# A change to a kernel

A Trainium2 kernel in raw Bass. Each change is traced through the code before it is run; then its result is given, and at the end why.

## The inputs

From the reference program:

~~~python
kernel_name = 'mk_gnn_preln_d2_gnn_r8_868b84'
~~~

The reference program's inputs, by name, type and shape:

~~~text
x: float32 [10000, 64]
src: int32 [160000]
dst: int32 [160000]
edge_attr_64: float32 [160000, 64]
L0_gnn_encW: float32 [64, 64]
L0_gnn_encb: float32 [64]
L0_gnn_eencW: float32 [64, 64]
L0_gnn_eencb: float32 [64]
L0_gnn_convW1: float32 [4, 64, 128]
L0_gnn_convb1: float32 [4, 128]
L0_gnn_convLnG: float32 [4, 128]
L0_gnn_convLnB: float32 [4, 128]
L0_gnn_convW2: float32 [4, 128, 64]
L0_gnn_convb2: float32 [4, 64]
L0_gnn_t: float32 [4]
L0_gnn_normG: float32 [4, 64]
L0_gnn_normB: float32 [4, 64]
L0_gnn_linW: float32 [64, 64]
L0_gnn_linb: float32 [64]
L1_gnn_WQ: float32 [64, 64]
L1_gnn_bQ: float32 [64]
L1_gnn_WK: float32 [64, 64]
L1_gnn_bK: float32 [64]
L1_gnn_WE: float32 [64, 64]
L1_gnn_bE: float32 [64]
L1_gnn_WV: float32 [64, 64]
L1_gnn_bV: float32 [64]
~~~

## The kernel

This version passes the check below. Parts that the changes do not touch are left out, as marked.

~~~python
from contextlib import ExitStack
import concourse.bass as bass
from concourse import mybir
N, E, D = 10000, 160000, 64
L, H = 4, 8
P = 128
EP = E // P
T = 25
NCH = EP // T
NPAIR = NCH // 2
NP = 125
NJ = N // NP
G = 8
NG = NJ // G
NGP = NG // 2
W = T + 1
WM = T + 2
HB = 128
HR = -(-N // HB)
BIG = 1.0e30
EPS, LN_EPS = 1e-7, 1e-5
C = 2
GATH = 16 * T
NGATH = 16 * G
INV_SQRT_HD = (D // H) ** -0.5
F32, I32, BF16 = mybir.dt.float32, mybir.dt.int32, mybir.dt.bfloat16
ALU, ACT, AX = mybir.AluOpType, mybir.ActivationFunctionType, mybir.AxisListType
def gnn_kernel(nc, a, out):
    ctx = ExitStack()
    with ctx:
        def sb(name, shape, dt=F32):
            return ctx.enter_context(nc.sbuf_tensor(name, shape, dt))
        def sem(name):
            return ctx.enter_context(nc.semaphore(name))
        def dram(name, shape, dt=F32):
            return nc.dram_tensor(name, shape, dt, kind="Internal").ap()
        def flat(t):
            return t[:, :, :].rearrange("p a b -> p (a b)")
        def groups(t, c):
            return t.rearrange("p (g c) -> p g c", c=c)
        xtab = dram("xtab", (N, D))
# ... lines 42 to 56 left out
        encw = sb("encw", [D + 1, D])
        linw = sb("linw", [D + 1, D])
        kvqw = sb("kvqw", [D + 1, 3 * D])
        w1 = sb("w1", [D + 1, L * 2 * D])
        w1m = sb("w1m", [D + 1, L])
        w2 = sb("w2", [2 * D, L * D])
        b2 = sb("b2", [1, L * D])
        lng = sb("lng", [2 * D, L])
        lnb = sb("lnb", [2 * D, L])
        tcol = sb("tcol", [P, L])
        ng = sb("ng", [NP, L * D])
        nb = sb("nb", [NP, L * D])
        ones1 = sb("ones1", [1, P])
        epscol = sb("epscol", [P, 1])
        attr = [sb(f"attr{s}", [D + 1, T * P]) for s in range(2)]
        idx = [sb(f"idx{s}", [P, T], I32) for s in range(2)]
        kvg = [sb(f"kvg{s}", [P, T, 2 * D]) for s in range(2)]
        rows = [sb(f"rows{s}", [P, T, 2 * D]) for s in range(2)]
        zbuf = sb("zbuf", [P, D, T])
# ... lines 76 to 109 left out
        nd = [kvg[s][0:NP, 0:G, :] for s in range(2)]
        xold = [groups(flat(rows[s])[0:NP, 0:G * D], D) for s in range(2)]
        xnew = [groups(flat(rows[s])[0:NP, G * D:2 * G * D], D) for s in range(2)]
        kvq = [groups(flat(rows[s])[0:NP, 2 * G * D:5 * G * D], 3 * D) for s in range(2)]
        recd = groups(flat(zbuf)[0:NP, 0:G * D], D)
        h0 = groups(flat(zbuf)[0:NP, G * D:2 * G * D], D)
        h0T = sb("h0T", [D + 1, G * P])
        sqb = groups(flat(mbuf[0])[0:NP, 0:2 * G * D], 2 * D)
        hn = groups(flat(mbuf[1])[0:NP, 0:2 * G * D], 2 * D)
        hrT = flat(wbuf)[:, 0:G * P]
        lnx = groups(flat(dscan)[0:NP, 0:G * D], D)
        lnsq = groups(flat(dscan)[0:NP, G * D:2 * G * D], D)
        ss, std, rstd = (sb(n, [NP, G]) for n in ("ss", "std", "rstd"))
        mu, ss2, std2, rstd2 = (sb(n, [NP, G]) for n in ("mu", "ss2", "std2", "rstd2"))
        PS = ctx.enter_context(nc.psum_tensor("PS", [P, 4096], F32))
        ea = [PS[:, s * 2048:s * 2048 + T * D].rearrange("p (t c) -> p t c", c=D) for s in range(2)]
        psT = PS[0:D, 0:G * P].rearrange("p (g c) -> p g c", c=P)
        psH = PS[0:NP, 1024:2048].rearrange("p (g c) -> p g c", c=2 * D)
        psN = PS[:, 2048:3072].rearrange("p (g c) -> p g c", c=P)
        psX = PS[0:NP, 3072:3072 + G * D].rearrange("p (g c) -> p g c", c=D)
# ... lines 130 to 172 left out
        x3 = x_res[:, :].rearrange("p (j c) -> p j c", c=D)
# ... lines 174 to 176 left out
        dp_in, zero_done, onehots, hist, passT, offs = (sem(n) for n in "dp_in zero_done onehots hist passT offs".split())
# ... lines 178 to 181 left out
        ea_done, z_done, m_done, l_done, flag_done = (sem(n) for n in "ea_done z_done m_done l_done flag_done".split())
        s_done, w_done, hadd_done, hred_done, hmax_done, cs_done = (
            sem(n) for n in "s_done w_done hadd_done hred_done hmax_done cs_done".split())
        er_done, fr_done, e_done, f_done = (sem(n) for n in "er_done fr_done e_done f_done".split())
        me_done, d_done, n_done, cd_done, cn_done, rows_done = (
            sem(n) for n in "me_done d_done n_done cd_done cn_done rows_done".split())
        reset_done = sem("reset_done")
        tail_done, br_pe, br_dve, br_act = (sem(n) for n in "tail_done br_pe br_dve br_act".split())
        head_in, head_out = sem("head_in"), sem("head_out")
        nidx_in = [sem(f"nidx_in{s}") for s in range(2)]
        nd_in = [sem(f"nd_in{s}") for s in range(2)]
        xold_in = [sem(f"xold_in{s}") for s in range(2)]
        xnew_out = [sem(f"xnew_out{s}") for s in range(2)]
        rec_done, agg_done, h0_done, h0T_done, h0c_done, hw1_done, sq_done, ss_done, std_done, rstd_done = (
            sem(n) for n in "rec_done agg_done h0_done h0T_done h0c_done hw1_done sq_done ss_done std_done rstd_done".split())
        hn_done, hnT_done, hr_done, hw2_done, xadd_done = (
            sem(n) for n in "hn_done hnT_done hr_done hw2_done xadd_done".split())
        ln_dve, ln_std, aff_done, xnew_done = (sem(n) for n in "ln_dve ln_std aff_done xnew_done".split())
        p_ln, p_std, p_h, p_hT, p_hc, p_x, p_new = (
            sem(n) for n in "p_ln p_std p_h p_hT p_hc p_x p_new".split())
        p_out = [sem(f"p_out{s}") for s in range(2)]
        q_in = [sem(f"q_in{s}") for s in range(2)]
        q_free = sem("q_free")
        q_out = [sem(f"q_out{s}") for s in range(2)]
# ... lines 206 to 210 left out
        keep_done, qv_done, qsc_done, qc_done, kq_done, sr_done, c1_done, c2_done, ex_done, msg_done, ssc_done, sc_done, ro_done = (
            sem(n) for n in ("keep_done qv_done qsc_done qc_done kq_done sr_done c1_done c2_done ex_done msg_done "
                             "ssc_done sc_done ro_done").split())
# ... lines 214 to 218 left out
        o_done = sem("o_done")
        LNK = 7
        BRK = 13
        NW = 20
        block = ctx.enter_context(nc.Block())
        held = {e: sem(f"held_{e}") for e in ("sp", "pool", "act", "pe", "dve")}
        def hold(eng, name):
            eng.sem_inc(held[name], 1)
        @block.sync
        def _(sp):
            sp.dma_start(dst_i, dst_v).then_inc(dst_in, 16)
            sp.dma_start(x_res[:, :], x_v.rearrange("p j c -> p (j c)")).then_inc(x_in, 16)
            loads = [
# ... lines 232 to 235 left out
                (kvqw[0:D, 0:D], a["WK"]), (kvqw[D:D + 1, 0:D], a["bK"].unsqueeze(0)),
                (kvqw[0:D, D:2 * D], a["WV"]), (kvqw[D:D + 1, D:2 * D], a["bV"].unsqueeze(0)),
                (kvqw[0:D, 2 * D:3 * D], a["WQ"]), (kvqw[D:D + 1, 2 * D:3 * D], a["bQ"].unsqueeze(0)),
                (w1[0:D, :].rearrange("k (l n) -> k l n", l=L), a["convW1"].rearrange("l k n -> k l n")),
                (w1[D:D + 1, :], a["convb1"].rearrange("l n -> (l n)").unsqueeze(0)),
                (w2[:, :].rearrange("k (l n) -> k l n", l=L), a["convW2"].rearrange("l k n -> k l n")),
                (b2[:, :], a["convb2"].rearrange("l n -> (l n)").unsqueeze(0)),
                (lng[:, :], a["convLnG_T"]), (lnb[:, :], a["convLnB_T"]),
            ]
            assert len(loads) == NW
            for dst, src in loads:
                sp.dma_start(dst, src).then_inc(w_in, 16)
            sp.dma_start(tcol[:, :], a["t"].partition_broadcast(P)).then_inc(w_in, 16)
            for dst, src in ((ng, a["normG"]), (nb, a["normB"])):
                sp.dma_start(dst[:, 0:(L - 1) * D], src[1:L, :].rearrange("l c -> (l c)").partition_broadcast(NP)).then_inc(w_in, 16)
                sp.dma_start(dst[:, (L - 1) * D:], src[0, :].partition_broadcast(NP)).then_inc(w_in, 16)
            sp.wait_ge(dve_pro, 1)
            sp.dma_start(dprev[1:P, :], dst_v[0:P - 1, EP - 1:EP], allow_slow_non_contiguous=True).then_inc(dp_in, 16)
            sp.wait_ge(dve_pro, 2)
            sp.dma_start(ndrows[E:E + 1, :], nrow).then_inc(const_out, 16)
# ... lines 256 to 259 left out
            with sp.Fori(0, NGP) as i:
                for s in range(2):
                    q = sp.snap(i * 2 + s)
                    sp.wait_ge(p_new, q + 1)
                    sp.dma_start(xtab_v[:, bass.ds(q * G, G), :], xnew[s]).then_inc(p_out[s], 16)
            sp.wait_ge(dve_pro, 5)
            sp.dma_start(cnttab, cntbuf).then_inc(cnt_out, 16)
# ... lines 267 to 271 left out
            sp.wait_ge(tab_out, 32)
            def load_chunk(c, g, u, s):
                sp.wait_ge(ea_done, g + 1)
                sp.dma_start(attr[s][0:D, :], attrT[:, c, :]).then_inc(attr_in[s], 16)
                sp.wait_ge(z_done, g + 1)
                sp.dma_start(idx[s][:, :], src_v[:, bass.ds(c * T, T)]).then_inc(idx_in[s], 16)
            def load_group(layer, j, s):
                u = sp.snap(layer * NGP + j)
                sp.wait_ge(h0_done, u * 2 + s + 1)
                sp.dma_start(nidx[s][:, :], endtab[:, bass.ds((j * 2 + s) * G, G)]).then_inc(nidx_in[s], 16)
                sp.dma_start(xold[s], xtab_v[:, bass.ds((j * 2 + s) * G, G), :]).then_inc(xold_in[s], 16)
            def store_group(layer, j, s):
                sp.wait_ge(xnew_done, layer * NG + j * 2 + s + 1)
                sp.dma_start(xtab_v[:, bass.ds((j * 2 + s) * G, G), :], xnew[s]).then_inc(xnew_out[s], 16)
            with sp.Fori(0, L) as layer:
                with sp.Fori(0, NPAIR) as i:
                    for s in range(2):
                        c = sp.snap(i * 2 + s)
                        load_chunk(c, sp.snap(layer * NCH + c), sp.snap(layer * NPAIR + i), s)
                for s in range(2):
                    sp.wait_ge(stored[s], layer * (16 * NPAIR) + 16 * (NPAIR + 1))
                for s in range(2):
                    load_group(layer, 0, s)
                with sp.Fori(0, NGP - 1) as j:
                    for s in range(2):
                        store_group(layer, j, s)
                        load_group(layer, j + 1, s)
                for s in range(2):
                    store_group(layer, NGP - 1, s)
            with sp.Fori(0, NGP) as i:
                for s in range(2):
                    q = sp.snap(i * 2 + s)
                    sp.wait_ge(q_kc, q + 1)
                    for n in range(2):
                        sp.wait_ge(xnew_out[n], 16 * (L * NGP + 1))
                    sp.dma_start(xold[s], xtab_v[:, bass.ds(q * G, G), :]).then_inc(q_in[s], 16)
                    sp.dma_start(xnew[s], x_v[:, bass.ds(q * G, G), :]).then_inc(q_in[s], 16)
                    sp.wait_ge(q_free, q + 1)
                    hold(sp, "sp")
                    sp.dma_start(nidx[s][:, :], starttab[:, bass.ds(q * G, G)]).then_inc(q_in[s], 16)
            for s in range(2):
                sp.wait_ge(q_sc[s], NGP * NGATH)
                sp.wait_ge(q_out[s], NGP * 32 + 32)
            with sp.Fori(0, NPAIR) as i:
                for s in range(2):
# ... lines 317 to 320 left out
            for s in range(2):
                sp.wait_ge(ms_out[s], 16 * (NPAIR + 1))
            def load_out(j, s):
                sp.wait_ge(o_done, j * 2 + s + 1)
                sp.dma_start(nidx[s][:, :], endtab[:, bass.ds((j * 2 + s) * G, G)]).then_inc(o_idx[s], 16)
            def store_out(j, s):
                sp.wait_ge(o_done, j * 2 + s + 1 + C)
                sp.dma_start(out_v[:, bass.ds((j * 2 + s) * G, G), :], xnew[s]).then_inc(o_out[s], 16)
# ... lines 329 to 427 left out
        def _(act):
# ... lines 429 to 438 left out
            def flags_and_logits(c, g, s, layer):
                act.wait_ge(s_done, g + C)
                act.activation(flagx[:, :, 1:T + 1],
                               start_f[:, bass.ds(c * T + 1, T)].unsqueeze(1).to_broadcast([P, D, T]),
                               ACT.Copy, scale=-BIG).then_inc(flag_done, 1)
                act.wait_ge(m_done, g + 1 + C)
                act.wait_ge(cs_done, g + C)
                hold(act, "act")
                act.activation(lbuf[:, :, 1:T + 1], mbuf[s][:, :, :], ACT.Copy, scale=tcol[:, bass.ds(layer, 1)]).then_inc(l_done, 1)
            def exponentials(g):
                act.wait_ge(w_done, g + 1 + C)
                act.wait_ge(cn_done, g + C)
                act.activation(ebuf[:, :, 1:W], wbuf[:, :, :], ACT.Relu, scale=-1.0).then_inc(er_done, 1)
                act.activation(fbuf[:, :, 1:W], wbuf[:, :, :], ACT.Relu).then_inc(fr_done, 1)
                act.wait_ge(er_done, g + 1 + C)
                act.activation(ebuf[:, :, 1:W], ebuf[:, :, 1:W], ACT.Exp, scale=-1.0).then_inc(e_done, 1)
                act.wait_ge(fr_done, g + 1 + C)
                act.activation(fbuf[:, :, 1:W], fbuf[:, :, 1:W], ACT.Exp, scale=-1.0).then_inc(f_done, 1)
            def store_rows(c, g, u, s):
                act.wait_ge(n_done, g + 1 + C)
                act.wait_ge(stored[s], u * 16 + 16)
                act.activation(rows[s][:, :, 0:D].rearrange("p t c -> p c t"), nscan[:, :, 1:W], ACT.Copy)
                act.activation(rows[s][:, :, D:2 * D].rearrange("p t c -> p c t"), dscan[:, :, 1:W], ACT.Copy).then_inc(rows_done, 1)
                act.wait_ge(rows_done, g + 1 + C)
                act.dma_start(nd_v[:, bass.ds(c * T, T), :], rows[s][:, :, :]).then_inc(stored[s], 16)
            with act.Fori(0, L) as layer:
                g0 = act.snap(layer * NCH)
                u0 = act.snap(layer * NPAIR)
                act.wait_ge(reset_done, layer + 1)
                flags_and_logits(0, g0, 0, layer)
                exponentials(g0)
# ... lines 470 to 479 left out
                store_rows(NCH - 1, g0 + (NCH - 1), u0 + (NPAIR - 1), 1)
                act.activation(tailr[:, :, :], smax[:, :, T].unsqueeze(1).to_broadcast([P, 2, D]), ACT.Copy).then_inc(tail_done, 1)
                act.wait_ge(br_dve, layer * BRK + 4)
                act.activation(g12[:, :, :], g12[:, :, :], ACT.Exp).then_inc(br_act, 1)
                act.wait_ge(br_dve, layer * BRK + 10)
                act.activation(ab[:, :, :], ab[:, :, :], ACT.Exp).then_inc(br_act, 1)
                with act.Fori(0, NG) as j:
                    q = act.snap(layer * NG + j)
                    act.wait_ge(h0T_done, q + 1)
                    act.activation(h0T[0:D, :].rearrange("p (g c) -> p g c", c=P)[:, :, 0:NP], psT[:, :, 0:NP], ACT.Copy).then_inc(h0c_done, 1)
                    act.wait_ge(hw1_done, q + 1)
                    act.activation(sqb, psH, ACT.Square).then_inc(sq_done, 1)
                    act.wait_ge(ss_done, q + 1)
                    act.activation(std[:, :], ss[:, :], ACT.Sqrt, bias=epscol[0:NP, :], scale=1.0 / (2 * D)).then_inc(std_done, 1)
                    act.wait_ge(hnT_done, q + 1)
                    act.activation(hrT.rearrange("p (g c) -> p g c", c=P)[:, :, 0:NP], psN[:, :, 0:NP], ACT.Relu,
                                   bias=lnb[:, bass.ds(layer, 1)], scale=lng[:, bass.ds(layer, 1)]).then_inc(hr_done, 1)
                    act.wait_ge(ln_dve, q * LNK + 5)
                    act.activation(std2[:, :], ss2[:, :], ACT.Sqrt, bias=epscol[0:NP, :], scale=1.0 / D).then_inc(ln_std, 1)
            for s in range(2):
                act.sem_inc(q_out[s], 32)
            with act.Fori(0, NGP) as i:
                for s in range(2):
                    q = act.snap(i * 2 + s)
                    act.wait_ge(q_hT, q + 1)
                    act.activation(h0T[0:D, :].rearrange("p (g c) -> p g c", c=P)[:, :, 0:NP], psT[:, :, 0:NP], ACT.Copy).then_inc(q_hc, 1)
                    act.wait_ge(q_ln, q * LNK + 5)
                    act.activation(std2[:, :], ss2[:, :], ACT.Sqrt, bias=epscol[0:NP, :], scale=1.0 / D).then_inc(q_std, 1)
                    act.wait_ge(q_h2T, q + 1)
                    act.activation(h0T[0:D, :].rearrange("p (g c) -> p g c", c=P)[:, :, 0:NP], psT[:, :, 0:NP], ACT.Copy).then_inc(q_h2c, 1)
                    act.wait_ge(q_kvq, q + 1)
                    act.wait_ge(q_out[s], i * 32 + 32)
                    act.wait_ge(q_free, q + 1)
                    act.activation(kvq[s], psK[:, :, 0:3 * D], ACT.Copy).then_inc(q_kc, 1)
                    act.wait_ge(q_kc, q + 1 + C)
                    act.dma_start(kvtab_v[:, bass.ds(q * G, G), :], kvq[s][:, :, 0:2 * D]).then_inc(q_out[s], 16)
                    act.dma_start(qtab_v[:, bass.ds(q * G, G), :], kvq[s][:, :, 2 * D:3 * D]).then_inc(q_out[s], 16)
            act.wait_ge(a_reset, 1)
            with act.Fori(0, NPAIR) as i:
                for s in range(2):
                    c = act.snap(i * 2 + s)
                    act.wait_ge(ssc_done, c + C)
                    act.activation(keepx[:, :, 1:W], start_f[:, bass.ds(c * T, T)].unsqueeze(1).to_broadcast([P, D, T]),
                                   ACT.Copy, bias=1.0, scale=-1.0).then_inc(keep_done, 1)
# ... lines 524 to 534 left out
        def _(pe):
            pe.sem_inc(ea_done, C)
            pe.sem_inc(hist, C)
            def transposes(out, rows_, last):
                hold(pe, "pe")
                for k in range(G):
                    ins = pe.transpose(out[:, k, 0:NP], rows_[:, k, :], ident[0:NP, 0:NP])
                ins.then_inc(last, 1)
# ... lines 543 to 555 left out
            with pe.Fori(0, NPAIR) as i:
                for s in range(2):
                    pe.wait_ge(onehots, i * 2 + s + 1 + C)
                    for k in range(T):
                        ins = pe.matmul(psHist, oh_hi[s][:, k, :], oh_lo[s][:, k, :], start=False, stop=False)
                    ins.then_inc(hist, 1)
            pe.matmul(psHist, zero_b[:, 0:HR], zero_b, start=False, stop=True).then_inc(hist, 1)
            pe.wait_ge(dve_pro, 6)
            pe.matmul(psOff, tri[0:NP, 0:NP], cum[:, NJ - 1:NJ], start=True, stop=True).then_inc(offs, 1)
            def edge_terms(g, u, s, weight):
                pe.wait_ge(attr_in[s], u * 16 + 16)
                pe.wait_ge(z_done, g + 1)
                for k in range(T):
                    ins = pe.matmul(ea[s][:, k, :], attr[s][:, k * P:(k + 1) * P], weight[:, :], start=True, stop=True)
                ins.then_inc(ea_done, 1)
            pe.wait_ge(dve_pro, 8)
            with pe.Fori(0, L) as layer:
# ... lines 573 to 576 left out
                pe.wait_ge(cn_done, layer * NCH + NCH + C)
                pe.transpose(psA, tailr[:, :, :].rearrange("p a c -> p (a c)"), ident[:, :])
                pe.transpose(psB, rows[1][:, T - 1, :], ident[:, :]).then_inc(br_pe, 1)
                pe.wait_ge(br_dve, layer * BRK + 6)
                pe.transpose(psA2, rsc[:, 0:P], ident[:, :])
                pe.transpose(psB2, xsc[:, 0:P], ident[:, :]).then_inc(br_pe, 1)
                with pe.Fori(0, NG) as j:
                    q = pe.snap(layer * NG + j)
                    pe.wait_ge(h0_done, q + 1 + C)
                    transposes(psT, h0, h0T_done)
                    pe.wait_ge(h0c_done, q + 1)
                    for k in range(G):
                        ins = pe.matmul(psH[:, k, :], h0T[:, k * P:k * P + NP], w1[:, bass.ds(layer * (2 * D), 2 * D)], start=True, stop=True)
                    ins.then_inc(hw1_done, 1)
                    pe.wait_ge(hn_done, q + 1)
                    transposes(psN, hn, hnT_done)
                    pe.wait_ge(hr_done, q + 1)
                    for k in range(G):
                        pe.matmul(psX[:, k, :], hrT[:, k * P:k * P + NP], w2[:, bass.ds(layer * D, D)], start=True, stop=False)
                        ins = pe.matmul(psX[:, k, :], ones1[:, 0:NP], b2[:, bass.ds(layer * D, D)], start=False, stop=True)
                    ins.then_inc(hw2_done, 1)
                pe.wait_ge(xadd_done, layer * NG + NG)
            with pe.Fori(0, NGP) as i:
                for s in range(2):
                    q = pe.snap(i * 2 + s)
                    pe.wait_ge(q_in[s], i * 48 + 48)
                    transposes(psT, xold[s], q_hT)
                    pe.wait_ge(q_hc, q + 1)
                    for k in range(G):
                        ins = pe.matmul(psX[:, k, :], h0T[:, k * P:k * P + NP], linw[:, :], start=True, stop=True)
                    ins.then_inc(q_lin, 1)
                    pe.wait_ge(q_h, q + 1)
                    transposes(psT, h0, q_h2T)
                    pe.wait_ge(q_h2c, q + 1)
                    pe.wait_ge(q_kc, q + C)
                    for k in range(G):
                        ins = pe.matmul(psK[:, k, 0:3 * D], h0T[:, k * P:k * P + NP], kvqw[:, :], start=True, stop=True)
                    ins.then_inc(q_kvq, 1)
            pe.wait_ge(q_kc, NG + C)
            with pe.Fori(0, NPAIR) as i:
                for s in range(2):
                    edge_terms(pe.snap(i * 2 + (s + L * NCH)), pe.snap(i + L * NPAIR), s, wew)
            pe.wait_ge(ro_done, NCH + C)
            pe.transpose(psA[0:D, :], msout[1][:, T - 1, :], ident[:, :]).then_inc(b_pe, 1)
            pe.wait_ge(b_dve, 1)
            pe.transpose(psB2[:, 0:D], xsc[0:D, 0:P], ident[0:D, 0:D]).then_inc(b_pe, 1)
        @block.vector
        def _(v):
            for x in (z_done, m_done, s_done, w_done, cs_done, me_done, d_done, n_done, cd_done, cn_done,
                      h0_done, onehots, msg_done, qsc_done, ssc_done, o_done):
                v.sem_inc(x, C)
            for s in range(2):
                v.sem_inc(xnew_out[s], 16)
                v.sem_inc(o_out[s], 16)
                v.sem_inc(p_out[s], 16)
            chain = sem("dve_chain")
            count = [0, 0]
            def link(ins):
                count[0] += 1
                ins.then_inc(chain, 1)
                v.wait_ge(chain, count[0])
            def signal(ins):
                count[1] += 1
                ins.then_inc(dve_pro, 1)
                v.wait_ge(dve_pro, count[1])
            signal(v.memset(dprev, -1))
            v.memset(nrow[:, 0:D], 0.0)
            signal(v.memset(nrow[:, D:2 * D], 1.0))
            signal(v.memset(mebuf[:, :, :], 0.0))
            for s in range(2):
                v.memset(attr[s][D:D + 1, :], 1.0)
            v.memset(h0T[:, :], 1.0)
            v.memset(ones1[:, :], 1.0)
            v.memset(rsc[:, 0:1], -BIG)
            v.memset(xsc[:, 0:1], 0.0)
            link(v.memset(epscol[:, :], LN_EPS))
            v.wait_ge(w_in, 16 * (NW + 5))
            w1v = w1[:, :].rearrange("k (l n) -> k l n", l=L)
            link(v.tensor_reduce(w1m[:, :], w1v, AX.X, ALU.add))
            link(v.tensor_scalar(w1m[:, :], w1m[:, :], 1.0 / (2 * D), None, ALU.mult))
            link(v.tensor_tensor(w1v, w1v, w1m[:, :].unsqueeze(2).to_broadcast([D + 1, L, 2 * D]), ALU.subtract))
            def layer_norm(x, q, steps, std_sem):
                hold(v, "dve")
                v.tensor_reduce(mu[:, :], x, AX.X, ALU.add).then_inc(steps, 1)
                v.wait_ge(steps, q * LNK + 1)
                v.tensor_scalar(mu[:, :], mu[:, :], 1.0 / D, None, ALU.mult).then_inc(steps, 1)
                v.wait_ge(steps, q * LNK + 2)
                v.tensor_tensor(lnx, x, mu[:, :].unsqueeze(2).to_broadcast([NP, G, D]), ALU.subtract).then_inc(steps, 1)
                v.wait_ge(steps, q * LNK + 3)
                v.tensor_tensor(lnsq, lnx, lnx, ALU.mult).then_inc(steps, 1)
                v.wait_ge(steps, q * LNK + 4)
                v.tensor_reduce(ss2[:, :], lnsq, AX.X, ALU.add).then_inc(steps, 1)
                v.wait_ge(std_sem, q + 1)
                v.reciprocal(rstd2[:, :], std2[:, :]).then_inc(steps, 1)
                v.wait_ge(steps, q * LNK + 6)
                v.tensor_tensor(lnx, lnx, rstd2[:, :].unsqueeze(2).to_broadcast([NP, G, D]), ALU.mult).then_inc(steps, 1)
                v.wait_ge(steps, q * LNK + 7)
            v.wait_ge(x_in, 16)
            with v.Fori(0, NGP) as i:
                for s in range(2):
                    q = v.snap(i * 2 + s)
                    layer_norm(x3[:, bass.ds(q * G, G), :], q, p_ln, p_std)
                    v.tensor_scalar(h0, lnx, 0.0, None, ALU.max).then_inc(p_h, 1)
                    v.wait_ge(p_x, q + 1)
                    v.wait_ge(p_out[s], i * 16 + 16)
# ... lines 682 to 745 left out
            def message(c, g, u, s):
                v.wait_ge(gathered[s], u * GATH + GATH)
                v.wait_ge(ea_done, g + 1 + C)
                v.wait_ge(cs_done, g + C)
                v.tensor_tensor(zbuf[:, :, :], ea[s].rearrange("p t c -> p c t"), xg[s].rearrange("p t c -> p c t"),
                                ALU.add).then_inc(z_done, 1)
                v.wait_ge(z_done, g + 1 + C)
                v.tensor_scalar(mbuf[s][:, :, :], zbuf[:, :, :], 0.0, EPS, ALU.max, ALU.add).then_inc(m_done, 1)
            def maximum(c, g, s):
                v.wait_ge(l_done, g + 1 + C)
                v.wait_ge(cs_done, g + C)
                v.tensor_tensor_scan(flat(smax), flat(lbuf), flat(flagx), -BIG, ALU.max, ALU.add).then_inc(s_done, 1)
                v.wait_ge(s_done, g + 1 + C)
                v.wait_ge(f_done, g + C)
                v.tensor_tensor(wbuf[:, :, :], lbuf[:, :, 1:T + 1], smax[:, :, 0:T], ALU.subtract).then_inc(w_done, 1)
                v.tensor_tensor(zbuf[:, :, :], lbuf[:, :, 1:T + 1],
                                headneg[:, bass.ds(c * T, T)].unsqueeze(1).to_broadcast([P, D, T]), ALU.add).then_inc(hadd_done, 1)
                v.wait_ge(hadd_done, g + 1)
                v.tensor_reduce(headr2[:, :], zbuf[:, :, :], AX.X, ALU.max).then_inc(hred_done, 1)
                v.wait_ge(hred_done, g + 1)
                v.tensor_tensor(headr[:, :], headr[:, :], headr2[:, :], ALU.max).then_inc(hmax_done, 1)
                v.wait_ge(hmax_done, g + 1)
                v.tensor_copy(lbuf[:, :, 0], smax[:, :, T]).then_inc(cs_done, 1)
            def sums(g, s):
                v.wait_ge(f_done, g + 1 + C)
                v.wait_ge(cn_done, g + C)
                v.tensor_tensor(mebuf[:, :, 1:W], mbuf[s][:, :, :], ebuf[:, :, 1:W], ALU.mult).then_inc(me_done, 1)
                v.wait_ge(rows_done, g + C)
                v.tensor_tensor_scan(flat(dscan), flat(fbuf), flat(ebuf), 0.0, ALU.mult, ALU.add).then_inc(d_done, 1)
                v.wait_ge(me_done, g + 1 + C)
                v.tensor_tensor_scan(flat(nscan), flat(fbuf), flat(mebuf), 0.0, ALU.mult, ALU.add).then_inc(n_done, 1)
                v.wait_ge(d_done, g + 1 + C)
                v.tensor_copy(ebuf[:, :, 0], dscan[:, :, T]).then_inc(cd_done, 1)
                v.wait_ge(n_done, g + 1 + C)
                v.tensor_copy(mebuf[:, :, 0], nscan[:, :, T]).then_inc(cn_done, 1)
            with v.Fori(0, L) as layer:
                g0 = v.snap(layer * NCH)
                u0 = v.snap(layer * NPAIR)
                v.memset(lbuf[:, :, 0:1], -BIG)
                v.memset(ebuf[:, :, 0:1], 0.0)
                v.memset(mebuf[:, :, 0:1], 0.0)
                v.memset(headr[:, :], -BIG).then_inc(reset_done, 1)
                v.wait_ge(reset_done, layer + 1)
                message(0, g0, u0, 0)
                maximum(0, g0, 0)
                with v.Fori(0, NPAIR - 1) as i:
                    for s in range(2):
                        c = v.snap(i * 2 + s)
                        g = v.snap(g0 + c)
                        message(c + 1, g + 1, u0 + i + s, 1 - s)
# ... lines 796 to 801 left out
                step = [0]
                def bridge(ins):
                    step[0] += 1
                    ins.then_inc(br_dve, 1)
                    v.wait_ge(br_dve, layer * BRK + step[0])
                v.wait_ge(br_pe, layer * 2 + 1)
# ... lines 808 to 821 left out
                bridge(v.tensor_tensor(nd2[0], nd2[1], ab[:, 0, :].unsqueeze(1).to_broadcast([P, 2, D]), ALU.mult))
                v.wait_ge(head_in, layer * 16 + 16)
                bridge(v.tensor_tensor(nd2[2], nd2[2], ab[:, 1, :].unsqueeze(1).to_broadcast([P, 2, D]), ALU.mult))
                bridge(v.tensor_tensor(fixed[:, :], fixed[:, :], headnd[:, :], ALU.add))
                assert step[0] == BRK
                hold(v, "dve")
                with v.Fori(0, NGP) as j:
                    for s in range(2):
                        q = v.snap(layer * NG + j * 2 + s)
                        u = v.snap(layer * NGP + j)
                        grp = bass.ds((j * 2 + s) * G, G)
                        v.wait_ge(nd_in[s], u * NGATH + NGATH)
                        v.reciprocal(recd, nd[s][:, :, D:2 * D]).then_inc(rec_done, 1)
                        v.wait_ge(rec_done, q + 1)
                        v.tensor_tensor(recd, recd, nd[s][:, :, 0:D], ALU.mult).then_inc(agg_done, 1)
                        v.wait_ge(agg_done, q + 1)
                        v.wait_ge(xold_in[s], u * 16 + 16)
                        v.tensor_tensor(h0, recd, xold[s], ALU.add).then_inc(h0_done, 1)
                        v.wait_ge(sq_done, q + 1)
                        v.tensor_reduce(ss[:, :], sqb, AX.X, ALU.add).then_inc(ss_done, 1)
                        v.wait_ge(std_done, q + 1)
                        v.reciprocal(rstd[:, :], std[:, :]).then_inc(rstd_done, 1)
                        v.wait_ge(rstd_done, q + 1)
                        v.tensor_tensor(hn, psH, rstd[:, :].unsqueeze(2).to_broadcast([NP, G, 2 * D]), ALU.mult).then_inc(hn_done, 1)
                        v.wait_ge(hw2_done, q + 1)
                        v.tensor_tensor(x3[:, grp, :], x3[:, grp, :], psX, ALU.add).then_inc(xadd_done, 1)
                        v.wait_ge(xadd_done, q + 1)
                        layer_norm(x3[:, grp, :], q, ln_dve, ln_std)
                        v.tensor_tensor(lnx, lnx, ng[:, bass.ds(layer * D, D)].unsqueeze(1).to_broadcast([NP, G, D]), ALU.mult).then_inc(aff_done, 1)
                        v.wait_ge(aff_done, q * 2 + 1)
                        v.tensor_tensor(lnx, lnx, nb[:, bass.ds(layer * D, D)].unsqueeze(1).to_broadcast([NP, G, D]), ALU.add).then_inc(aff_done, 1)
                        v.wait_ge(aff_done, q * 2 + 2)
                        v.wait_ge(xnew_out[s], u * 16 + 16)
                        v.tensor_scalar(xnew[s], lnx, 0.0, None, ALU.max).then_inc(xnew_done, 1)
                        v.wait_ge(xnew_done, q + 1)
            with v.Fori(0, NGP) as i:
                for s in range(2):
                    q = v.snap(i * 2 + s)
                    grp = bass.ds(q * G, G)
                    v.wait_ge(q_lin, q + 1)
                    v.wait_ge(q_in[s], i * 48 + 48)
                    v.tensor_tensor(x3[:, grp, :], psX, xnew[s], ALU.add).then_inc(q_x1, 1)
                    v.wait_ge(q_x1, q + 1)
                    layer_norm(x3[:, grp, :], q, q_ln, q_std)
                    v.tensor_scalar(h0, lnx, 0.0, None, ALU.max).then_inc(q_h, 1)
                    v.wait_ge(q_h, q + 1)
            v.wait_ge(qhead_in, 16)
            v.wait_ge(q_kc, NG + C)
            v.memset(keepx[:, :, 0:1], 0.0)
            v.tensor_copy(ebuf[:, :, 0], qhead[:, :])
# ... lines 872 to 915 left out
def kernel(x, src, dst, edge_attr_64, **w):
# ... lines 917 to 920 left out
    ins = {"x": x, "src": src, "dst": dst,
           "attrT": np.asarray(edge_attr_64).reshape(P, EP, D).transpose(2, 1, 0).reshape(D, E),
           "convLnG_T": w["L0_gnn_convLnG"].T, "convLnB_T": w["L0_gnn_convLnB"].T}
    for n in ("encW", "encb", "eencW", "eencb", "convW1", "convb1", "convW2", "convb2", "t", "normG", "normB", "linW", "linb"):
        ins[n] = w["L0_gnn_" + n]
    for n in ("WQ", "bQ", "WK", "bK", "WE", "bE", "WV", "bV"):
        ins[n] = w["L1_gnn_" + n]
    nc = bacc.Bacc("TRN2", target_bir_lowering=False, num_devices=1)
    arrays, aps = {}, {}
    for n, v in ins.items():
        v = np.ascontiguousarray(v)
        arrays["in_" + n] = v
        aps[n] = nc.dram_tensor("in_" + n, v.shape, mybir.dt.from_np(v.dtype), kind="ExternalInput").ap()
    out = nc.dram_tensor("out", (N, D), F32, kind="ExternalOutput").ap()
# ... lines 935 to 938 left out
~~~

## The check

Each version is built for the chip and then run in the instruction-level simulator with its race detector on. The run must end, and the outputs must be finite and agree with the reference within bounds. A version can fail by a data race, a semaphore race, a deadlock, NaN or inf, wrong values, a read of memory that it has not written, or a refusal by the build. The simulator fills memory that was never written with NaN and refuses most reads of bytes that still belong to an earlier tile.

## Change 1, to the kernel above

~~~diff
--- before.py
+++ after.py
@@ -60,13 +60,14 @@
         w1 = sb("w1", [D + 1, L * 2 * D])
         w1m = sb("w1m", [D + 1, L])
         w2 = sb("w2", [2 * D, L * D])
-        b2 = sb("b2", [1, L * D])
+        b2 = sb("b2", [NP, L * D])
+        w2m = sb("w2m", [2 * D, L])
+        b2m = sb("b2m", [NP, L])
         lng = sb("lng", [2 * D, L])
         lnb = sb("lnb", [2 * D, L])
         tcol = sb("tcol", [P, L])
         ng = sb("ng", [NP, L * D])
         nb = sb("nb", [NP, L * D])
-        ones1 = sb("ones1", [1, P])
         epscol = sb("epscol", [P, 1])
         attr = [sb(f"attr{s}", [D + 1, T * P]) for s in range(2)]
         idx = [sb(f"idx{s}", [P, T], I32) for s in range(2)]
@@ -185,7 +186,7 @@
         er_done, fr_done, e_done, f_done = (sem(n) for n in "er_done fr_done e_done f_done".split())
         me_done, d_done, n_done, cd_done, cn_done, rows_done = (
             sem(n) for n in "me_done d_done n_done cd_done cn_done rows_done".split())
-        reset_done = sem("reset_done")
+        reset_done, bias_done = sem("reset_done"), sem("bias_done")
         tail_done, br_pe, br_dve, br_act = (sem(n) for n in "tail_done br_pe br_dve br_act".split())
         head_in, head_out = sem("head_in"), sem("head_out")
         nidx_in = [sem(f"nidx_in{s}") for s in range(2)]
@@ -196,7 +197,8 @@
             sem(n) for n in "rec_done agg_done h0_done h0T_done h0c_done hw1_done sq_done ss_done std_done rstd_done".split())
         hn_done, hnT_done, hr_done, hw2_done, xadd_done = (
             sem(n) for n in "hn_done hnT_done hr_done hw2_done xadd_done".split())
-        ln_dve, ln_std, aff_done, xnew_done = (sem(n) for n in "ln_dve ln_std aff_done xnew_done".split())
+        sq2_done, ss2_done, std2_done, rstd2_done, aff_done, xnew_done = (
+            sem(n) for n in "sq2_done ss2_done std2_done rstd2_done aff_done xnew_done".split())
         p_ln, p_std, p_h, p_hT, p_hc, p_x, p_new = (
             sem(n) for n in "p_ln p_std p_h p_hT p_hc p_x p_new".split())
         p_out = [sem(f"p_out{s}") for s in range(2)]
@@ -239,7 +241,7 @@
                 (w1[0:D, :].rearrange("k (l n) -> k l n", l=L), a["convW1"].rearrange("l k n -> k l n")),
                 (w1[D:D + 1, :], a["convb1"].rearrange("l n -> (l n)").unsqueeze(0)),
                 (w2[:, :].rearrange("k (l n) -> k l n", l=L), a["convW2"].rearrange("l k n -> k l n")),
-                (b2[:, :], a["convb2"].rearrange("l n -> (l n)").unsqueeze(0)),
+                (b2[:, :], a["convb2"].rearrange("l n -> (l n)").partition_broadcast(NP)),
                 (lng[:, :], a["convLnG_T"]), (lnb[:, :], a["convLnB_T"]),
             ]
             assert len(loads) == NW
@@ -294,8 +296,8 @@
                     load_group(layer, 0, s)
                 with sp.Fori(0, NGP - 1) as j:
                     for s in range(2):
+                        load_group(layer, j + 1, s)
                         store_group(layer, j, s)
-                        load_group(layer, j + 1, s)
                 for s in range(2):
                     store_group(layer, NGP - 1, s)
             with sp.Fori(0, NGP) as i:
@@ -483,19 +485,54 @@
                 act.activation(g12[:, :, :], g12[:, :, :], ACT.Exp).then_inc(br_act, 1)
                 act.wait_ge(br_dve, layer * BRK + 10)
                 act.activation(ab[:, :, :], ab[:, :, :], ACT.Exp).then_inc(br_act, 1)
-                with act.Fori(0, NG) as j:
-                    q = act.snap(layer * NG + j)
+                def transposed(q):
                     act.wait_ge(h0T_done, q + 1)
                     act.activation(h0T[0:D, :].rearrange("p (g c) -> p g c", c=P)[:, :, 0:NP], psT[:, :, 0:NP], ACT.Copy).then_inc(h0c_done, 1)
+                def squares(q):
                     act.wait_ge(hw1_done, q + 1)
                     act.activation(sqb, psH, ACT.Square).then_inc(sq_done, 1)
                     act.wait_ge(ss_done, q + 1)
                     act.activation(std[:, :], ss[:, :], ACT.Sqrt, bias=epscol[0:NP, :], scale=1.0 / (2 * D)).then_inc(std_done, 1)
+                def normed():
+                    for k in range(G):
+                        ins = act.activation(hn[:, k, :], psH[:, k, :], ACT.Copy, scale=rstd[:, k:k + 1])
+                    ins.then_inc(hn_done, 1)
+                def hidden(q):
                     act.wait_ge(hnT_done, q + 1)
+                    hold(act, "act")
                     act.activation(hrT.rearrange("p (g c) -> p g c", c=P)[:, :, 0:NP], psN[:, :, 0:NP], ACT.Relu,
                                    bias=lnb[:, bass.ds(layer, 1)], scale=lng[:, bass.ds(layer, 1)]).then_inc(hr_done, 1)
-                    act.wait_ge(ln_dve, q * LNK + 5)
-                    act.activation(std2[:, :], ss2[:, :], ACT.Sqrt, bias=epscol[0:NP, :], scale=1.0 / D).then_inc(ln_std, 1)
+                def residual_squares(j, q):
+                    act.wait_ge(xadd_done, q + 1 + C)
+                    hold(act, "act")
+                    act.activation(lnsq, x3[:, bass.ds(j * G, G), :], ACT.Square).then_inc(sq2_done, 1)
+                def residual_std(q):
+                    act.wait_ge(ss2_done, q + 1)
+                    act.activation(std2[:, :], ss2[:, :], ACT.Sqrt, bias=epscol[0:NP, :], scale=1.0 / D).then_inc(std2_done, 1)
+                q0 = act.snap(layer * NG)
+                transposed(q0)
+                squares(q0)
+                transposed(q0 + 1)
+                act.wait_ge(rstd_done, q0 + 1)
+                normed()
+                hidden(q0)
+                with act.Fori(1, NG - 1) as j:
+                    q = act.snap(q0 + j)
+                    squares(q)
+                    transposed(q + 1)
+                    act.wait_ge(rstd_done, q + 1)
+                    normed()
+                    residual_squares(j - 1, q - 1)
+                    hidden(q)
+                    residual_std(q - 1)
+                squares(q0 + (NG - 1))
+                act.wait_ge(rstd_done, q0 + NG)
+                normed()
+                residual_squares(NG - 2, q0 + (NG - 2))
+                hidden(q0 + (NG - 1))
+                residual_std(q0 + (NG - 2))
+                residual_squares(NG - 1, q0 + (NG - 1))
+                residual_std(q0 + (NG - 1))
             for s in range(2):
                 act.sem_inc(q_out[s], 32)
             with act.Fori(0, NGP) as i:
@@ -580,22 +617,40 @@
                 pe.wait_ge(br_dve, layer * BRK + 6)
                 pe.transpose(psA2, rsc[:, 0:P], ident[:, :])
                 pe.transpose(psB2, xsc[:, 0:P], ident[:, :]).then_inc(br_pe, 1)
-                with pe.Fori(0, NG) as j:
-                    q = pe.snap(layer * NG + j)
+                def sums_T(q):
                     pe.wait_ge(h0_done, q + 1 + C)
                     transposes(psT, h0, h0T_done)
+                def times_w1(q):
                     pe.wait_ge(h0c_done, q + 1)
                     for k in range(G):
                         ins = pe.matmul(psH[:, k, :], h0T[:, k * P:k * P + NP], w1[:, bass.ds(layer * (2 * D), 2 * D)], start=True, stop=True)
                     ins.then_inc(hw1_done, 1)
+                def hidden_T(q):
                     pe.wait_ge(hn_done, q + 1)
                     transposes(psN, hn, hnT_done)
+                def times_w2(q):
                     pe.wait_ge(hr_done, q + 1)
+                    pe.wait_ge(xadd_done, q + C)
+                    hold(pe, "pe")
                     for k in range(G):
-                        pe.matmul(psX[:, k, :], hrT[:, k * P:k * P + NP], w2[:, bass.ds(layer * D, D)], start=True, stop=False)
-                        ins = pe.matmul(psX[:, k, :], ones1[:, 0:NP], b2[:, bass.ds(layer * D, D)], start=False, stop=True)
+                        ins = pe.matmul(psX[:, k, :], hrT[:, k * P:k * P + NP], w2[:, bass.ds(layer * D, D)], start=True, stop=True)
                     ins.then_inc(hw2_done, 1)
-                pe.wait_ge(xadd_done, layer * NG + NG)
+                q0 = pe.snap(layer * NG)
+                sums_T(q0)
+                times_w1(q0)
+                sums_T(q0 + 1)
+                hidden_T(q0)
+                with pe.Fori(1, NG - 1) as j:
+                    q = pe.snap(q0 + j)
+                    times_w1(q)
+                    sums_T(q + 1)
+                    times_w2(q - 1)
+                    hidden_T(q)
+                times_w1(q0 + (NG - 1))
+                times_w2(q0 + (NG - 2))
+                hidden_T(q0 + (NG - 1))
+                times_w2(q0 + (NG - 1))
+                pe.wait_ge(xadd_done, layer * NG + NG + C)
             with pe.Fori(0, NGP) as i:
                 for s in range(2):
                     q = pe.snap(i * 2 + s)
@@ -623,7 +678,7 @@
         @block.vector
         def _(v):
             for x in (z_done, m_done, s_done, w_done, cs_done, me_done, d_done, n_done, cd_done, cn_done,
-                      h0_done, onehots, msg_done, qsc_done, ssc_done, o_done):
+                      h0_done, xadd_done, onehots, msg_done, qsc_done, ssc_done, o_done):
                 v.sem_inc(x, C)
             for s in range(2):
                 v.sem_inc(xnew_out[s], 16)
@@ -646,15 +701,15 @@
             for s in range(2):
                 v.memset(attr[s][D:D + 1, :], 1.0)
             v.memset(h0T[:, :], 1.0)
-            v.memset(ones1[:, :], 1.0)
             v.memset(rsc[:, 0:1], -BIG)
             v.memset(xsc[:, 0:1], 0.0)
             link(v.memset(epscol[:, :], LN_EPS))
             v.wait_ge(w_in, 16 * (NW + 5))
-            w1v = w1[:, :].rearrange("k (l n) -> k l n", l=L)
-            link(v.tensor_reduce(w1m[:, :], w1v, AX.X, ALU.add))
-            link(v.tensor_scalar(w1m[:, :], w1m[:, :], 1.0 / (2 * D), None, ALU.mult))
-            link(v.tensor_tensor(w1v, w1v, w1m[:, :].unsqueeze(2).to_broadcast([D + 1, L, 2 * D]), ALU.subtract))
+            for weight, mean, k, n in ((w1, w1m, D + 1, 2 * D), (w2, w2m, 2 * D, D), (b2, b2m, NP, D)):
+                wv = weight[:, :].rearrange("k (l n) -> k l n", l=L)
+                link(v.tensor_reduce(mean[:, :], wv, AX.X, ALU.add))
+                link(v.tensor_scalar(mean[:, :], mean[:, :], 1.0 / n, None, ALU.mult))
+                link(v.tensor_tensor(wv, wv, mean[:, :].unsqueeze(2).to_broadcast([k, L, n]), ALU.subtract))
             def layer_norm(x, q, steps, std_sem):
                 hold(v, "dve")
                 v.tensor_reduce(mu[:, :], x, AX.X, ALU.add).then_inc(steps, 1)
@@ -786,6 +841,8 @@
                 v.memset(mebuf[:, :, 0:1], 0.0)
                 v.memset(headr[:, :], -BIG).then_inc(reset_done, 1)
                 v.wait_ge(reset_done, layer + 1)
+                v.tensor_tensor(x3, x3, b2[:, bass.ds(layer * D, D)].unsqueeze(1).to_broadcast([NP, NJ, D]), ALU.add).then_inc(bias_done, 1)
+                v.wait_ge(bias_done, layer + 1)
                 message(0, g0, u0, 0)
                 maximum(0, g0, 0)
                 with v.Fori(0, NPAIR - 1) as i:
@@ -825,35 +882,76 @@
                 bridge(v.tensor_tensor(fixed[:, :], fixed[:, :], headnd[:, :], ALU.add))
                 assert step[0] == BRK
                 hold(v, "dve")
-                with v.Fori(0, NGP) as j:
-                    for s in range(2):
-                        q = v.snap(layer * NG + j * 2 + s)
-                        u = v.snap(layer * NGP + j)
-                        grp = bass.ds((j * 2 + s) * G, G)
-                        v.wait_ge(nd_in[s], u * NGATH + NGATH)
-                        v.reciprocal(recd, nd[s][:, :, D:2 * D]).then_inc(rec_done, 1)
-                        v.wait_ge(rec_done, q + 1)
-                        v.tensor_tensor(recd, recd, nd[s][:, :, 0:D], ALU.mult).then_inc(agg_done, 1)
-                        v.wait_ge(agg_done, q + 1)
-                        v.wait_ge(xold_in[s], u * 16 + 16)
-                        v.tensor_tensor(h0, recd, xold[s], ALU.add).then_inc(h0_done, 1)
-                        v.wait_ge(sq_done, q + 1)
-                        v.tensor_reduce(ss[:, :], sqb, AX.X, ALU.add).then_inc(ss_done, 1)
-                        v.wait_ge(std_done, q + 1)
-                        v.reciprocal(rstd[:, :], std[:, :]).then_inc(rstd_done, 1)
-                        v.wait_ge(rstd_done, q + 1)
-                        v.tensor_tensor(hn, psH, rstd[:, :].unsqueeze(2).to_broadcast([NP, G, 2 * D]), ALU.mult).then_inc(hn_done, 1)
-                        v.wait_ge(hw2_done, q + 1)
-                        v.tensor_tensor(x3[:, grp, :], x3[:, grp, :], psX, ALU.add).then_inc(xadd_done, 1)
-                        v.wait_ge(xadd_done, q + 1)
-                        layer_norm(x3[:, grp, :], q, ln_dve, ln_std)
-                        v.tensor_tensor(lnx, lnx, ng[:, bass.ds(layer * D, D)].unsqueeze(1).to_broadcast([NP, G, D]), ALU.mult).then_inc(aff_done, 1)
-                        v.wait_ge(aff_done, q * 2 + 1)
-                        v.tensor_tensor(lnx, lnx, nb[:, bass.ds(layer * D, D)].unsqueeze(1).to_broadcast([NP, G, D]), ALU.add).then_inc(aff_done, 1)
-                        v.wait_ge(aff_done, q * 2 + 2)
-                        v.wait_ge(xnew_out[s], u * 16 + 16)
-                        v.tensor_scalar(xnew[s], lnx, 0.0, None, ALU.max).then_inc(xnew_done, 1)
-                        v.wait_ge(xnew_done, q + 1)
+                q0 = v.snap(layer * NG)
+                n0 = v.snap(layer * NGP)
+                def reciprocals(u, s):
+                    v.wait_ge(nd_in[s], u * NGATH + NGATH)
+                    v.reciprocal(recd, nd[s][:, :, D:2 * D]).then_inc(rec_done, 1)
+                def aggregates(q, u, s):
+                    v.wait_ge(rec_done, q + 1)
+                    v.tensor_tensor(recd, recd, nd[s][:, :, 0:D], ALU.mult).then_inc(agg_done, 1)
+                    v.wait_ge(agg_done, q + 1)
+                    v.wait_ge(xold_in[s], u * 16 + 16)
+                    v.tensor_tensor(h0, recd, xold[s], ALU.add).then_inc(h0_done, 1)
+                def deviation(q):
+                    v.wait_ge(sq_done, q + 1)
+                    v.tensor_reduce(ss[:, :], sqb, AX.X, ALU.add).then_inc(ss_done, 1)
+                    v.wait_ge(std_done, q + 1)
+                    v.reciprocal(rstd[:, :], std[:, :]).then_inc(rstd_done, 1)
+                def residual(j, q):
+                    grp = bass.ds(j * G, G)
+                    v.wait_ge(hw2_done, q + 1)
+                    hold(v, "dve")
+                    v.tensor_tensor(x3[:, grp, :], x3[:, grp, :], psX, ALU.add).then_inc(xadd_done, 1)
+                def norm(j, q, u, s):
+                    v.wait_ge(sq2_done, q + 1)
+                    v.tensor_reduce(ss2[:, :], lnsq, AX.X, ALU.add).then_inc(ss2_done, 1)
+                    v.wait_ge(std2_done, q + 1)
+                    v.reciprocal(rstd2[:, :], std2[:, :]).then_inc(rstd2_done, 1)
+                    v.wait_ge(rstd2_done, q + 1)
+                    hold(v, "dve")
+                    v.tensor_tensor(lnx, x3[:, bass.ds(j * G, G), :], rstd2[:, :].unsqueeze(2).to_broadcast([NP, G, D]), ALU.mult).then_inc(aff_done, 1)
+                    v.wait_ge(aff_done, q * 3 + 1)
+                    v.tensor_tensor(lnx, lnx, ng[:, bass.ds(layer * D, D)].unsqueeze(1).to_broadcast([NP, G, D]), ALU.mult).then_inc(aff_done, 1)
+                    v.wait_ge(aff_done, q * 3 + 2)
+                    v.tensor_tensor(lnx, lnx, nb[:, bass.ds(layer * D, D)].unsqueeze(1).to_broadcast([NP, G, D]), ALU.add).then_inc(aff_done, 1)
+                    v.wait_ge(aff_done, q * 3 + 3)
+                    v.wait_ge(xnew_out[s], u * 16 + 16)
+                    v.tensor_scalar(xnew[s], lnx, 0.0, None, ALU.max).then_inc(xnew_done, 1)
+                reciprocals(n0, 0)
+                aggregates(q0, n0, 0)
+                v.wait_ge(h0T_done, q0 + 1)
+                reciprocals(n0, 1)
+                aggregates(q0 + 1, n0, 1)
+                deviation(q0)
+                v.wait_ge(h0T_done, q0 + 2)
+                reciprocals(n0 + 1, 0)
+                aggregates(q0 + 2, n0 + 1, 0)
+                with v.Fori(0, NGP - 2) as i:
+                    for n in range(2):
+                        j = v.snap(i * 2 + (n + 1))
+                        q = v.snap(q0 + j)
+                        u = v.snap(n0 + i)
+                        deviation(q)
+                        v.wait_ge(h0T_done, q + 2)
+                        reciprocals(u + 1 + n, 1 - n)
+                        residual(j - 1, q - 1)
+                        aggregates(q + 2, u + 1 + n, 1 - n)
+                        norm(j - 1, q - 1, u, n)
+                j = NG - 3
+                deviation(q0 + j)
+                v.wait_ge(h0T_done, q0 + (j + 2))
+                reciprocals(n0 + (NGP - 1), 1)
+                residual(j - 1, q0 + (j - 1))
+                aggregates(q0 + (j + 2), n0 + (NGP - 1), 1)
+                norm(j - 1, q0 + (j - 1), n0 + (NGP - 2), 0)
+                for j in (NG - 2, NG - 1):
+                    deviation(q0 + j)
+                    residual(j - 1, q0 + (j - 1))
+                    norm(j - 1, q0 + (j - 1), n0 + (j - 1) // 2, (j - 1) % 2)
+                residual(NG - 1, q0 + (NG - 1))
+                norm(NG - 1, q0 + (NG - 1), n0 + (NGP - 1), 1)
+                v.wait_ge(xnew_done, q0 + NG)
             with v.Fori(0, NGP) as i:
                 for s in range(2):
                     q = v.snap(i * 2 + s)
~~~

### Trace

**Step 1, the hunks.**
- SBUF: `b2` becomes `[NP, L*D]`; `w2m` and `b2m` are new; `ones1` is removed.
- Semaphores: `bias_done`, `sq2_done`, `ss2_done`, `std2_done`, `rstd2_done` are new; `ln_dve` and `ln_std` are removed.
- SP weights: `b2` is loaded by `partition_broadcast(NP)`.
- SP layer loop: `load_group(layer, j + 1, s)` now stands before `store_group(layer, j, s)`.
- ACT: the group loop is pipelined; it takes over the `hn` scaling and the `lnsq` squares.
- PE: the group loop is pipelined; the bias matmul is dropped; `times_w2` waits `xadd_done`.
- DVE start: `xadd_done` is raised by C = 2; `ones1` memset is dropped; `w2` and `b2` are centred.
- DVE layer start: `b2` is added to `x3`.
- DVE group loop: pipelined, with h0 up to three groups ahead of the norm.

**Step 2, the new weight operands.** Does anything read `b2`, `w2m` or `b2m` before a write? `b2` is filled by a load in the list that `assert len(loads) == NW` still counts, and `v.wait_ge(w_in, 16 * (NW + 5))` precedes the centring. Each mean is written by `tensor_reduce` under `link`, which waits on `chain` after every operation. The shapes agree: `w2` is [128, 4*64] with k = 128, n = 64; `b2` is [125, 4*64] with k = 125. The only printed uses of `ones1` are removed together. SBUF growth is about 32 bytes per partition, less the 512 bytes of `ones1`.

**Step 3, the bias and the mean.** Is the subtracted mean lost? `residual_squares` and `norm` use `x3` directly, without subtracting a mean. `w2` and `b2` are centred over their 64 columns, so each added update has zero mean. Whether `x3` starts a layer with zero mean depends on code partly left out, so values are not settled here. The add waits `bias_done` before `message` proceeds, and its operands are SBUF: [125, 80, 64] against a broadcast `b2`.

**Step 4, the first groups on PE and ACT.** Constants: NJ = 80, NG = 10, NGP = 5. Take layer 0.
- PE `sums_T(0)` writes `psT` (banks 0-1). `times_w1(0)` waits `h0c_done` 1, so ACT has read `psT` before `sums_T(1)` rewrites it.
- ACT `transposed(1)` rewrites `h0T` only after `squares(0)` waited `hw1_done` 1, so the matmuls have read it.
- `times_w1(1)` rewrites `psH` (banks 2-3) after `hidden_T(0)` waited `hn_done` 1. ACT is a strict FIFO, so the eight `normed` reads are done by then.
- `deviation(1)` waits `sq_done` 2, which follows that chain, so `rstd` is no longer being read for group 0.

`psN` is banks 4-5 and `psX` is bank 6, so no two of these stages share a bank. These early trips close on the quoted waits.

**Step 5, DVE order by hand.** `h0_done` starts at 2.
Prologue: group 0 takes `reciprocals(n0, 0)` and h0; then group 1 takes slot 1; then `deviation(0)`; then group 2 takes `reciprocals(n0 + 1, 0)` and h0. No `norm` has run.
Loop i = 0, n = 0: j = 1, q = 1, u = 0. The order is:
- `deviation(1)`, wait `h0T_done` 3;
- `reciprocals(1, 1)`: group 3, waiting `nd_in[1] >= 2*NGATH`;
- `residual(0, 0)`;
- `aggregates(3, 1, 1)`: waiting `xold_in[1] >= 32`;
- `norm(0, 0, 0, 0)`: the first increment of `xnew_done`.

So group 3's inputs must be present before group 0's `xnew` exists.

**Step 6, SP order by hand.** Can SP supply group 3 by then? The queue is: load 0, load 1; then j = 0, s = 0: load 2, store 0; s = 1: load 3, store 1; then load 4, store 2.
- Load 2 waits `h0_done >= 3`. Group 0's h0 raises 2 to 3, so it goes out.
- Store 0 waits `xnew_done >= layer * NG + 0 + 0 + 1` = 1.
- Load 3 waits `h0_done >= 4`, which group 1 satisfies, but SP cannot reach it until store 0's wait passes.

Load 3 is the second `xold_in[1]` increment in the layer. With only load 1 issued, `xold_in[1]` is 16, against 32 needed. Its `nidx[1]` contents are also what the gather for group 3 needs.

**Step 7, is the cycle closed?** DVE waits for group 3 (at `reciprocals` on the gather, and in any case at `aggregates` on `xold_in[1]`); that needs SP's load 3; SP is held at store 0 by `xnew_done`; `xnew_done` rises only in `norm(0)`, after `aggregates(3)` on the same DVE queue. Could an initial credit break it? The printed credit loop adds C to `h0_done` and `xadd_done`, not `xnew_done`; the passing version stores `xnew` on exactly this count, and a credit would have let it store before the write. Likewise its h0 waited `xold_in[s] >= u*16+16`, an uncredited count. The pool gather code is left out, but the `xold_in` wait alone closes the cycle. Moving load before store bought one group of lookahead; DVE needs loads through group 3 before store 0, and SP issues only through group 2.

**Step 8, remaining places.** The last trips have consistent counts: the tail `norm` calls use groups 7, 8, 9 with u = 3, 4, 4 and slots 1, 0, 1 from `(j - 1) // 2`, `(j - 1) % 2` and the last call, while `norm(NG - 4)` uses u = 3, slot 0. `times_w2(q)` waits `xadd_done >= q + 2`, meaning group q-1 was read out. The Q phase reads `xold` only after all stores. None of these is reached before the stall.

**Step 9, weighing.** The SP/DVE cycle is met in layer 0 at the first loop trip, on every schedule, because both queues are in order and their waits fixed. No earlier race appeared in the printed lines. The value question of step 3 lies later. The forecast is that the run stops in deadlock, with SP at store 0 and DVE waiting for group 3.

Verdict before the run: it deadlocks (chance of passing: 3 in 100).

### Result

The version deadlocked.

~~~text
DeadlockException: Deadlock detected!
simulate(): machine quiescent with 6 timeline(s) still parked — deadlock:
  Core 0: DVE waits for PL, PL waits for SP, SP waits for DVE.
  The program has branches, so an instruction said to be still to come may never run.
  Core 0: DVE is stuck at I-2781 (Reciprocal, kernel.py:889): nd_in1 (Sem157) is 128 and must be >= 256. PL I-731 (DMACopy, kernel.py:385) adds 16 on each pass of its loop, and PL is stuck in that loop at I-726; 7 more instructions would add to it.
  Core 0: PL is stuck at I-726 (RegisterAlu, just before kernel.py:385): nidx_in1 (Sem155) is 16 and must be >= 32. SP I-204 (DMACopy, kernel.py:283) adds 16 on each pass of its loop, and SP is stuck in that loop at I-3318; 1 more instruction would add to it.
  Core 0: SP is stuck at I-3318 (FusedRegOps, just before kernel.py:287): xnew_done (Sem182) is 0 and must be >= 1. DVE I-2835 (TensorScalarPtr, kernel.py:920) would add 1, but comes 20 instructions after I-2781, where DVE is stuck; 5 more instructions would add to it.
  Core 0: PE is stuck at I-1852 (EventSemaphore, just before kernel.py:578): h0_done (Sem164) is 5 and must be >= 6. DVE I-2717 (TensorTensor, kernel.py:895) adds 1 on each pass of its loop, and DVE is stuck in that loop at I-2781; 5 more instructions would add to it.
  Core 0: ACT is stuck at I-1372 (EventSemaphore, just before kernel.py:508): xadd_done (Sem176) is 2 and must be >= 3. DVE I-2784 (TensorTensor, kernel.py:905) would add 1, but comes 3 instructions after I-2781, where DVE is stuck; 5 more instructions would add to it.
~~~

## Trying a fix

Steps 6 and 7 found this. SP, stuck on `xnew_done` 0 against 1, is at store 0; PL's `nidx_in1` 16 against 32 lacks load 3; DVE's `nd_in1` 128 against 256 is the gather for group 3. SP must issue load m + 3 before store m.

~~~diff
--- before.py
+++ after.py
@@ -295,10 +295,13 @@
                 for s in range(2):
                     load_group(layer, 0, s)
-                with sp.Fori(0, NGP - 1) as j:
+                load_group(layer, 1, 0)
+                with sp.Fori(0, NGP - 2) as j:
                     for s in range(2):
-                        load_group(layer, j + 1, s)
+                        load_group(layer, j + 1 + s, 1 - s)
                         store_group(layer, j, s)
-                for s in range(2):
-                    store_group(layer, NGP - 1, s)
+                load_group(layer, NGP - 1, 1)
+                for j in (NGP - 2, NGP - 1):
+                    for s in range(2):
+                        store_group(layer, j, s)
             with sp.Fori(0, NGP) as i:
                 for s in range(2):
~~~

SP now issues loads 0 to 2, then load m + 3 before store m for m = 0 to 6, then stores 7 to 9: ten of each. Load m + 3 waits only for h0 of group m + 1, which DVE finishes before `norm(m)`, so no cycle remains. Slot reuse keeps its old waits. The main risk is hidden until now: without mean subtraction, values are right only if `x3` enters layer 0 centred, which left-out lines decide. Chance of passing: 84 in 100.

The patched version passed the check.

The run confirms that the stall is gone and that no race or wrong value shows up behind it. `x3` entering layer 0 centred, which the forecast left to left-out lines, is borne out only through the compared outputs. The patch cures the cycle (it was not run on a chip). Each load goes just early enough for DVE, so DVE's lookahead and the load-before-store order stay. No other printed place needs the mend.

## Why change 1 failed

The rule is that an in-order queue stops at its first unmet wait, so a load queued behind a store cannot go out while that store waits; the code and the message show it. The earlier kernel finished `xnew` for group 0 before starting group 2, so store 0 never depended on load 3. A chip would hang too: the Trainium skill's page on debugging hangs names unsatisfiable semaphore waits as a cause (not run).

The trace in hindsight. Steps 5 to 7 decided it, and they hold. One sentence of step 8 is false: "None of these is reached before the stall" does not hold for `times_w2`. PE is parked in `sums_T(3)`, where `h0_done` must be 6, and in its order `times_w2(0)` comes before that, so it had already run, its `xadd_done >= 2` met by the initial credit. The verdict does not rest on that sentence.

Step 7 noted the gather code as left out and rested on `xold_in[1]`; the message shows that the gather wait stops DVE first, and that it also hangs on load 3. Step 3 left the zero mean of `x3` open, on lines partly left out. The failing run does not settle it, but the patched version differs only in SP's order, and its outputs agreed with the reference in the simulator.

To carry over. When a software pipeline lengthens one engine's lookahead, count how many groups it consumes before each result signal, and check that the in-order loading queue issues that many loads before the store that waits on that signal, for the first store and for every later one.
